# A change to a kernel

A Trainium2 kernel in raw Bass. Each change is traced through the code before it is run; then its result is given, and at the end why.

## The inputs

The reference program's inputs, by name, type and shape:

~~~text
x: float32 [64, 32, 256]
ctx_512: float32 [64, 257, 64]
L0_xattn_Wq: float32 [256, 256]
L0_xattn_Wkv_expand: float32 [512, 64]
L0_xattn_Wout: float32 [256, 256]
L0_attn_g_norm: float32 [256]
L0_attn_Wq: float32 [256, 2048]
L0_attn_Wkv: float32 [256, 256]
L0_attn_Wout: float32 [2048, 256]
L0_attn_g_out: float32 [256]
L0_ffn_Wr: float32 [16, 256]
L0_ffn_br: float32 [16]
L0_ffn_W1: float32 [1024, 256]
L0_ffn_W2: float32 [256, 1024]
L1_xattn_Wq: float32 [2048, 256]
L1_xattn_w_kc_q: float32 [16, 128, 192]
L1_xattn_w_kc_kv: float32 [16, 128, 64]
L1_xattn_W_qr: float32 [16, 192, 64]
L1_xattn_W_kr: float32 [16, 64, 64]
L1_xattn_Wo: float32 [256, 2048]
L1_attn_Wq: float32 [16, 256, 16]
L1_attn_bq: float32 [16, 16]
L1_attn_Wk: float32 [4, 256, 16]
L1_attn_bk: float32 [4, 16]
L1_attn_Wv: float32 [4, 256, 16]
L1_attn_bv: float32 [4, 16]
L1_ffn_router_w: float32 [256, 8]
L1_ffn_gate_w: float32 [8, 256, 512]
L1_ffn_up_w: float32 [8, 256, 512]
L1_ffn_down_w: float32 [8, 512, 256]
~~~

## The kernel

This version passes the check below. Parts that the changes do not touch are left out, as marked.

~~~python
import concourse.bass as bass
from concourse import mybir
from contextlib import ExitStack
F32 = mybir.dt.float32
BF16 = mybir.dt.bfloat16
I32 = mybir.dt.int32
U32 = mybir.dt.uint32
ALU = mybir.AluOpType
ACT = mybir.ActivationFunctionType
X_AXIS = mybir.AxisListType.X
P = 128
BATCH, SEQ, DIM = 64, 32, 256
KEYS, CTX = 257, 64
TOKENS = BATCH * SEQ
TILES = TOKENS // P
TB = P // SEQ
KC = DIM // P
HEADS = 16
HD = DIM // HEADS
GROUPS = 4
PER = HEADS // GROUPS
DH = 128
# ... lines 23 to 39 left out
C_ONE = 2016
C_ALL = 2017
# ... lines 42 to 54 left out
def run_steps(engine, step, first, last, full_from, full_to, unroll=2, tiles=TILES):
# ... lines 56 to 69 left out
        self.nc, self.consts = nc, consts
# ... lines 71 to 92 left out
class RowNorm:
# ... lines 94 to 102 left out
    def __call__(self, link, x, out):
# ... lines 104 to 108 left out
        rstd = self.root(link)
# ... lines 110 to 135 left out
def wait_count(engine, semaphore, count):
    if not isinstance(count, int) or count > 0:
        engine.wait_ge(semaphore, count)
def small_attention(nc, name, scope, moments, x_sb, consts, ident, ident16, causal16, loaded, cross, w, ctx32=None, beside=None, background=None):
    sb, pb, sem = scope(name)
# ... lines 141 to 143 left out
    xnT = sb("xnT", [P, KC, P])
    srcT = sb("srcT", [kin, kchunks, TB, 4, SEQ])
    q_blocks = sb("q_blocks", [P, KC, TB, PER, SEQ])
    kT = sb("kT", [P, KC, P])
    v_blocks = [sb(f"v_blocks{u}", [P, TB * GROUPS, PER, HD]) for u in range(2)]
    scores_sb = sb("scores", [P, HEADS * SEQ])
    shifted = sb("shifted", [P, HEADS, SEQ])
    exps = sb("exps", [P, HEADS, SEQ])
    probs = sb("probs", [P, HEADS * SEQ])
    probsT = sb("probsT", [P, HEADS * SEQ])
# ... lines 154 to 156 left out
    oT = sb("oT", [P, KC, P])
    ps_T, ps_k = pb("ps_T"), pb("ps_k")
    ps_q, ps_v = pb("ps_q"), pb("ps_v")
    ps_scores = [pb("ps_scores0"), pb("ps_scores1")]
    ps_pT, ps_o = pb("ps_pT"), pb("ps_o")
    ps_out = ps_o
    vw = DIM if cross else GROUPS * HD
    xn_ready, turned, xnT_ready = sem("xn_ready"), sem("turned"), sem("xnT_ready")
    qk_made, v_made, q_ready, k_ready, v_ready = (sem(n) for n in ("qk_made", "v_made", "q_ready", "k_ready", "v_ready"))
    scores_made, scores_out, shifted_ready, exps_ready = (sem(n) for n in ("scores_made", "scores_out", "shifted_ready", "exps_ready"))
    probs_turned, probsT_ready = sem("probs_turned"), sem("probsT_ready")
    probs_ready, o_made, oT_ready, out_made, x_ready = (sem(n) for n in ("probs_ready", "o_made", "oT_ready", "out_made", "x_ready"))
    dve_roots, dve_s1, dve_s2 = (sem(n) for n in ("dve_roots", "dve_s1", "dve_s2"))
    with nc.Block() as block:
        @block.tensor
        def _(pe):
            for s, n in loaded:
                pe.wait_ge(s, n)
            def turn(t):
                pe.wait_ge(xn_ready, t + 1)
                for c in range(KC):
                    last = nc.tensor.transpose(ps_T[:, c * P:(c + 1) * P], xn[:, c * P:(c + 1) * P], ident)
                last.then_inc(turned, 1)
            def keys_queries(t):
                pe.wait_ge(xnT_ready, t + 1)
# ... lines 182 to 190 left out
            def values(t, half):
                wait_count(pe, v_ready, 2 * t + half)
                for n in range(2):
                    b = 2 * half + n
                    for c in range(kchunks):
                        last = nc.tensor.matmul(ps_v[:, n * DIM:n * DIM + vw], srcT[:, c, b, :, :].rearrange("p r k -> p (r k)"),
                                                w["v"][:, c, :], start=(c == 0), stop=(c == kchunks - 1))
                last.then_inc(v_made, 1)
            def scores(t):
                pe.wait_ge(q_ready, t + 1)
                pe.wait_ge(k_ready, t + 1)
                wait_count(pe, scores_out, t)
                for p in range(2):
                    nc.tensor.matmul(ps_scores[p][:, 0:256], ident16, causal16, start=True, stop=False, skip_group_check=True)
                    half = slice(64 * p, 64 * p + 64)
                    for m in range(KC):
                        for b in range(TB):
                            rows = slice(b * SEQ, (b + 1) * SEQ)
                            last = nc.tensor.matmul(ps_scores[p][rows, m * P:(m + 1) * P], kT[half, m, rows],
                                                    q_blocks[half, m, b, :, :].rearrange("p h q -> p (h q)"),
                                                    start=False, stop=True, skip_group_check=True)
                last.then_inc(scores_made, 1)
            def turn_probs(t):
                pe.wait_ge(probs_ready, t + 1)
# ... lines 215 to 217 left out
            def weigh(t, u):
                pe.wait_ge(v_ready, 2 * t + 2)
                pe.wait_ge(probsT_ready, t + 1)
                wait_count(pe, x_ready, t)
                for g in range(GROUPS):
                    m, p = g // 2, g % 2
                    half = slice(64 * p, 64 * p + 64)
                    for b in range(TB):
                        at = ((p * KC + m) * TB + b) * SEQ
                        last = nc.tensor.matmul(ps_o[half, m * P + b * SEQ:m * P + (b + 1) * SEQ],
                                                v_blocks[u][:, b * GROUPS + g, :, :].rearrange("p h d -> p (h d)"),
                                                probsT[:, at:at + SEQ], start=True, stop=True)
                last.then_inc(o_made, 1)
            def finish(t):
                pe.wait_ge(oT_ready, t + 1)
# ... lines 233 to 237 left out
                last.then_inc(out_made, 1)
# ... lines 239 to 261 left out
        def _(act):
            def turned_out(t):
                act.wait_ge(turned, t + 1)
                wait_count(act, v_made, 2 * t)
# ... lines 266 to 273 left out
                last.then_inc(xnT_ready, 1)
            def keys_out(t):
                act.wait_ge(qk_made, t + 1)
                if cross:
                    last = nc.scalar.copy(kT[:, :, :], ps_k[:, 0:DIM].rearrange("p (c t) -> p c t", c=KC))
                else:
                    for m in range(KC):
                        last = nc.scalar.activation(kT[:, m, :], ps_k[:, m * P:(m + 1) * P], ACT.Identity, bias=w["bk"][:, m:m + 1])
                last.then_inc(k_ready, 1)
            def values_out(t, u, half):
                act.wait_ge(v_made, 2 * t + half + 1)
                if half == 0:
                    wait_count(act, o_made, t - 1)
                for r in range(PER):
                    src = ps_v[:, :].rearrange("p (b n) -> p b n", b=2)[:, :, 0:vw]
                    if cross:
                        src = src.rearrange("p b (g r d) -> p b g r d", g=GROUPS, r=PER)[:, :, :, r, :]
                    else:
                        src = src.rearrange("p b (g d) -> p b g d", g=GROUPS)
                    dst = v_blocks[u][:, half * 8:(half + 1) * 8, r, :].rearrange("p (b g) d -> p b g d", b=2)
                    last = nc.scalar.activation(dst, src, ACT.Copy, scale=consts[:, C_RMASK + r:C_RMASK + r + 1])
                last.then_inc(v_ready, 1)
            def probsT_out(t):
                act.wait_ge(probs_turned, t + 1)
                nc.scalar.copy(probsT[:, :], ps_pT[:, :]).then_inc(probsT_ready, 1)
            def outputs_out(t):
                act.wait_ge(o_made, t + 1)
                o_view = ps_o[:, 0:DIM].rearrange("p (c t) -> p c t", c=KC)
                if cross:
                    nc.scalar.copy(oT[:, :, :], o_view).then_inc(oT_ready, 1)
                else:
                    for m in range(KC):
                        last = nc.scalar.activation(oT[:, m, :], o_view[:, m, :], ACT.Identity, bias=w["bv"][:, m:m + 1])
                    last.then_inc(oT_ready, 1)
            def exponentials(t):
                act.wait_ge(shifted_ready, t + 1)
                nc.scalar.activation(exps[:, :, :], shifted[:, :, :], ACT.Exp).then_inc(exps_ready, 1)
            for s, n in loaded:
                act.wait_ge(s, n)
            def step(i, u, live):
                if live(-1):
                    probsT_out(i - 1)
                if live(1):
                    keys_out(i + 1)
                if live(0):
                    exponentials(i)
                if live(-1):
                    outputs_out(i - 1)
                if live(1):
                    values_out(i + 1, 1 - u, 0)
                    values_out(i + 1, 1 - u, 1)
# ... lines 325 to 328 left out
        def _(dve):
# ... lines 330 to 333 left out
            def queries_out(t):
                dve.wait_ge(qk_made, t + 1)
                for m in range(KC):
                    src = ps_q[:, m * P:(m + 1) * P].rearrange("p (b q) -> p b q", b=TB)
                    mask = consts[:, C_QMASK:C_QMASK + PER]
                    src = src.unsqueeze(2).to_broadcast([P, TB, PER, SEQ])
                    mask = mask.unsqueeze(1).unsqueeze(3).to_broadcast([P, TB, PER, SEQ])
                    if cross:
                        last = nc.vector.tensor_tensor(q_blocks[:, m, :, :, :], src, mask, ALU.mult)
                    else:
                        last = None
                        for b in range(TB):
                            last = nc.vector.scalar_tensor_tensor(
                                out=q_blocks[:, m, b, :, :], in0=src[:, b, :, :], scalar=w["bq"][:, m:m + 1],
                                in1=mask[:, b, :, :], op0=ALU.add, op1=ALU.mult)
                last.then_inc(q_ready, 1)
            def softmax_tail(t):
                dve.wait_ge(exps_ready, t + 1)
                s2.tile(t)
                s2(nc.vector.reduce_sum(total[:, :], exps[:, :, :], axis=X_AXIS))
                s2(nc.vector.reciprocal(inverse[:, :], total[:, :]))
                s2.end()
                wait_count(dve, probs_turned, t)
                nc.vector.tensor_tensor(probs[:, :].rearrange("p (h k) -> p h k", h=HEADS), exps[:, :, :],
                                        inverse[:, :].unsqueeze(2).to_broadcast([P, HEADS, SEQ]), ALU.mult).then_inc(probs_ready, 1)
            def residual(t):
                dve.wait_ge(out_made, t + 1)
                nc.vector.tensor_tensor(row(x_sb, t), row(x_sb, t), ps_out[:, 0:DIM], ALU.add).then_inc(x_ready, 1)
                dve.wait_ge(x_ready, t + 1)
                moments.take(t, row(x_sb, t))
            def softmax_head(t):
                dve.wait_ge(scores_made, t + 1)
                for p in range(2):
                    last = nc.vector.transpose(scores_sb[:, p * 256:(p + 1) * 256], ps_scores[p][:, 0:256])
                last.then_inc(scores_out, 1)
                dve.wait_ge(scores_out, t + 1)
                s1.tile(t)
                view = scores_sb[:, :].rearrange("p (h k) -> p h k", h=HEADS)
                s1(nc.vector.reduce_max(top[:, :], view, axis=X_AXIS))
                nc.vector.tensor_tensor(shifted[:, :, :], view, top[:, :].unsqueeze(2).to_broadcast([P, HEADS, SEQ]),
                                        ALU.subtract).then_inc(shifted_ready, 1)
                s1.end()
            def normalise(t):
                wait_count(dve, turned, t)
                moments.apply(t, row(x_sb, t), xn[:, :]).then_inc(xn_ready, 1)
            def step(i, u, live):
                if live(0):
                    softmax_head(i)
                if live(1):
                    queries_out(i + 1)
                if live(2):
                    normalise(i + 2)
                if live(0):
                    softmax_tail(i)
                if live(-1):
                    residual(i - 1)
            run_steps(dve, step, -2, TILES, 2, TILES - 3)
def shared_key_attention(nc, name, scope, moments, x_sb, consts, ident, loaded, wq, wkv, wo, g_out):
    sb, pb, sem = scope(name)
# ... lines 393 to 426 stand in the diff
        @block.tensor
        def _(pe):
            for semaphore, n in loaded:
                pe.wait_ge(semaphore, n)
            def queries(t, u, g):
                if g == 0:
                    pe.wait_ge(s["xnT_ready"], t + 1)
                wait_count(pe, s["q_ready"], 4 * t + g - 1)
                for h in range(PER):
                    head = PER * g + h
                    for c in range(KC):
                        last = nc.tensor.matmul(ps_q[g % 2][:, h * P:(h + 1) * P], wq[:, c, head * DH:(head + 1) * DH],
                                                xnT[u][:, c, :], start=(c == 0), stop=(c == KC - 1))
# ... lines 440 to 515 stand in the diff
        @block.scalar
        def _(act):
            for semaphore, n in loaded:
# ... lines 519 to 545 stand in the diff
            def step(i, u, live):
# ... lines 547 to 561 stand in the diff
        @block.gpsimd
        def _(pool):
            def step(i, u, live):
# ... lines 565 to 578 stand in the diff
            moments.roots(dve, s["dve_roots"], EPS_LN2, 1.0 + LN_EPS)
            def normalise(t):
                moments.apply(t, row(x_sb, t), xn[:, :]).then_inc(s["xn_ready"], 1)
            def normalise_keys(t):
                dve.wait_ge(s["k_sum_ready"], t + 1)
                k_link.tile(t)
# ... lines 585 to 598 stand in the diff
                tail.tile(t)
                tail(nc.vector.reduce_sum(total[:, :], exps[:, :, :], axis=X_AXIS))
# ... lines 601 to 607 stand in the diff
                out_link.tile(t)
                out_link(out_norm(out_link, ps_out[:, 0:DIM], out_normed[:, :]))
                out_link(nc.vector.tensor_tensor(out_scaled[:, :], out_normed[:, :], g_out[:, :], ALU.mult))
                nc.vector.tensor_tensor(row(x_sb, t), row(x_sb, t), out_scaled[:, :], ALU.add).then_inc(s["x_ready"], 1)
                out_link.end()
                dve.wait_ge(s["x_ready"], t + 1)
# ... lines 614 to 626 stand in the diff
def block_routed_ffn(nc, name, scope, moments, x_sb, consts, ident, loaded, wr, br, w1, w2, sel16, background=None):
    sb, pb, sem = scope(name)
    blocks, top_k, chunks = 16, 4, 8
    xn = sb("xn", [P, DIM])
    xnT = sb("xnT", [P, KC, P])
    logits = sb("logits", [P, blocks])
    above = sb("above", [P, blocks, blocks])
    level = sb("level", [P, blocks, blocks])
    tied = sb("tied", [P, blocks, blocks])
    beaten = sb("beaten", [P, blocks, blocks])
    rank = sb("rank", [P, blocks])
    mask = sb("mask", [P, blocks])
    maskT = sb("maskT", [blocks, P], BF16)
    hidden = [sb(f"hidden{u}", [P, chunks, P]) for u in range(2)]
    masked = [sb(f"masked{u}", [P, chunks, P]) for u in range(2)]
    ps_T, ps_router, ps_out = pb("ps_T"), pb("ps_router"), pb("ps_out")
    ps_h = [pb("ps_h0"), pb("ps_h1")]
    ps_mask = pb("ps_mask", 1024)
    names = ("xn_ready turned xnT_ready logits_made mask_ready mask_turned maskT_ready h_made h_ready spread masked_ready "
             "out_made x_ready dve_roots dve_router").split()
    s = {n: sem(n) for n in names}
    with nc.Block() as block:
        if background:
            block.sync(background)
        @block.tensor
        def _(pe):
            for semaphore, n in loaded:
                pe.wait_ge(semaphore, n)
            def turn(t):
                pe.wait_ge(s["xn_ready"], t + 1)
                for c in range(KC):
                    last = nc.tensor.transpose(ps_T[:, c * P:(c + 1) * P], xn[:, c * P:(c + 1) * P], ident)
                last.then_inc(s["turned"], 1)
            def route(t):
                pe.wait_ge(s["xnT_ready"], t + 1)
                for c in range(KC):
                    last = nc.tensor.matmul(ps_router[:, 0:blocks], xnT[:, c, :], wr[:, c, :], start=(c == 0), stop=(c == KC - 1))
                last.then_inc(s["logits_made"], 1)
            def turn_mask(t):
                pe.wait_ge(s["mask_ready"], t + 1)
                nc.tensor.transpose(ps_router[0:blocks, P:2 * P], mask[:, :], ident).then_inc(s["mask_turned"], 1)
            def up(t):
                for half in range(2):
                    wait_count(pe, s["h_ready"], 2 * t + half - 1)
                    for j in range(chunks // 2):
                        f = half * chunks // 2 + j
                        for c in range(KC):
                            last = nc.tensor.matmul(ps_h[half][:, j * P:(j + 1) * P], w1[:, c, f * P:(f + 1) * P], xnT[:, c, :],
                                                    start=(c == 0), stop=(c == KC - 1))
# ... lines 676 to 683 left out
            def down(t, u):
                pe.wait_ge(s["masked_ready"], t + 1)
                wait_count(pe, s["x_ready"], t)
                for f in range(chunks):
                    last = nc.tensor.matmul(ps_out[:, 0:DIM], masked[u][:, f, :], w2[:, f, :], start=(f == 0), stop=(f == chunks - 1))
                last.then_inc(s["out_made"], 1)
# ... lines 690 to 703 left out
        def _(act):
            def maskT_out(t):
                act.wait_ge(s["mask_turned"], t + 1)
                nc.scalar.copy(maskT[:, :], ps_router[0:blocks, P:2 * P]).then_inc(s["maskT_ready"], 1)
# ... lines 708 to 713 left out
            def turned_out(t):
                act.wait_ge(s["turned"], t + 1)
                nc.scalar.copy(xnT[:, :, :], ps_T[:, 0:DIM].rearrange("p (c t) -> p c t", c=KC)).then_inc(s["xnT_ready"], 1)
# ... lines 717 to 725 left out
        def _(dve):
# ... lines 727 to 730 left out
            def normalise(t):
                wait_count(dve, s["turned"], t)
                moments.apply(t, row(x_sb, t), xn[:, :]).then_inc(s["xn_ready"], 1)
# ... lines 734 to 747 left out
            def apply_mask(t, u):
                dve.wait_ge(s["h_ready"], 2 * t + 2)
                dve.wait_ge(s["spread"], t + 1)
                nc.vector.tensor_tensor(masked[u][:, :, :].rearrange("p f t -> p (f t)"), ps_mask[:, :],
                                        hidden[u][:, :, :].rearrange("p f t -> p (f t)"), ALU.mult).then_inc(s["masked_ready"], 1)
            def residual(t):
                dve.wait_ge(s["out_made"], t + 1)
                nc.vector.tensor_tensor(row(x_sb, t), row(x_sb, t), ps_out[:, 0:DIM], ALU.add).then_inc(s["x_ready"], 1)
                dve.wait_ge(s["x_ready"], t + 1)
# ... lines 757 to 769 left out
def fold_weights(nc, name, scope, consts, ident, loaded, raw, a_w, b_w, lastT, last_roped, diag):
    sb, pb, sem = scope(name)
# ... lines 772 to 783 left out
    with nc.Block() as block:
        @block.gpsimd
        def _(pool):
# ... lines 787 to 794 left out
            nc.gpsimd.tensor_tensor(last_cos[:, :], kv[:, :], cos, ALU.mult).then_inc(s["last_products"], 1)
            nc.gpsimd.tensor_tensor(last_sin[:, low], kv[:, high], sin[:, low], ALU.mult).then_inc(s["last_products"], 1)
            nc.gpsimd.tensor_tensor(last_sin[:, high], kv[:, low], sin[:, high], ALU.mult).then_inc(s["last_products"], 1)
            pool.wait_ge(s["last_products"], 3)
            for n in range(2):
                nc.gpsimd.tensor_tensor(last_twice[:, n, :], last_cos[:, :], last_sin[:, :], ALU.add).then_inc(s["last_ready"], 1)
# ... lines 801 to 866 left out
        def _(act):
# ... lines 868 to 872 left out
            nc.scalar.copy(lastT[:, :], ps_last[:, 0:BATCH]).then_inc(s["last_out"], 1)
def latent_attention(nc, name, scope, moments, x_sb, consts, ident, ctx_d, last_roped, a_w, b_w, lastT, diag, background=None):
    sb, pb, sem = scope(name)
# ... lines 876 to 878 left out
    xnT = sb("xnT", [P, KC, P])
    qT = [sb(f"qT{u}", [P, TB, HEADS // 2, SEQ]) for u in range(2)]
# ... lines 881 to 884 left out
    kT = [sb(f"kT{u}", [P, TB, KEYS]) for u in range(2)]
# ... lines 886 to 893 left out
    ps_scores = pb("ps_scores", 2048)
    ps_t = [pb("ps_t0"), pb("ps_t1")]
    ps_o, ps_m = pb("ps_o"), pb("ps_m")
# ... lines 897 to 900 left out
    with nc.Block() as block:
# ... lines 902 to 915 left out
        def _(pool):
# ... lines 917 to 920 left out
            def step(t, u, live):
# ... lines 922 to 934 left out
                nc.gpsimd.tensor_tensor(kv[u][:, :, :, :, :].rearrange("p b j n d -> p (b j) n d"),
                                        kv_cos[:, :, :].rearrange("p b (j d) -> p (b j) d", j=2).unsqueeze(2).to_broadcast(twice),
                                        kv_sin[:, :, :, :].rearrange("p b j d -> p (b j) d").unsqueeze(2).to_broadcast(twice),
                                        ALU.add).then_inc(s["kv_ready"], 1)
            run_steps(pool, step, 0, TILES - 1, 2, TILES - 1)
        @block.tensor
        def _(pe):
            def turn(t):
                pe.wait_ge(s["xn_ready"], t + 1)
                wait_count(pe, s["k_out"], 2 * t)
                wait_count(pe, s["x_ready"], t - 2)
                for c in range(KC):
                    last = nc.tensor.transpose(ps_m[:, c * P:(c + 1) * P], xn[:, c * P:(c + 1) * P], ident)
                last.then_inc(s["turned"], 1)
            def queries(t, part):
                if part == 0:
                    pe.wait_ge(s["xnT_ready"], t + 1)
# ... lines 952 to 958 left out
                last.then_inc(s["q_made"], 1)
            def keys(t, u, part):
                pe.wait_ge(s["kv_ready"], t + 1)
                for b in range(2):
                    for j in range(2):
                        last = nc.tensor.transpose(ps_m[:, (2 * b + j) * P:(2 * b + j + 1) * P],
                                                   kv[u][:, 2 * part + b, j, :, :].rearrange("p n d -> p (n d)"), ident)
                last.then_inc(s["k_turned"], 1)
# ... lines 967 to 973 left out
            def finish(t):
# ... lines 975 to 978 left out
                last.then_inc(s["out_made"], 1)
            def scores(t, u, b):
                if b == 0:
                    pe.wait_ge(s["q_out"], 2 * t + 2)
                    pe.wait_ge(s["k_out"], 2 * t + 2)
                for k in range(blocks):
                    wait_count(pe, s["exps_ready"], 4 * (TB * t + b) - 3 + k)
                    rows = slice(64 * (k % 2), 64 * (k % 2) + 64)
                    last = nc.tensor.matmul(ps_scores[:, 512 * k:512 * k + KEYS],
                                            qT[u][rows, b, 4 * (k // 2):4 * (k // 2) + 4, :].rearrange("p m q -> p (m q)"),
                                            kT[u][rows, b, :], start=True, stop=True)
                last.then_inc(s["scores_made"], 1)
            def turn_exps(n, v):
                pe.wait_ge(s["exps_ready"], 4 * n + 4)
# ... lines 993 to 995 left out
                nc.tensor.transpose(ps_o[0:blocks, DIM:DIM + P], exps[v][:, :, KEYS - 1], ident).then_inc(s["last_turned"], 1)
                for j in range(2):
# ... lines 998 to 1000 left out
                    last.then_inc(s[f"turned{j}"], 1)
            def weigh(n, v, t_par, diag_count, b, is_last):
                if is_last:
                    pe.wait_ge(s["ctx_ready"], n)
                else:
                    pe.wait_ge(s["last_out"], n + 2)
                for j in range(2):
                    pe.wait_ge(s[f"out{j}"], n + 1)
                if b == 0:
                    pe.wait_ge(s[f"diag_in{t_par}"], diag_count)
                nc.tensor.matmul(ps_o[:, 0:DIM], lastT_exps[v][:, :], diag[t_par][:, b, :], start=True, stop=False,
                                 skip_group_check=True)
                for k in range(blocks):
                    for j in range(2):
                        last = nc.tensor.matmul(ps_o[:, k * CTX:(k + 1) * CTX], expsT[v][j][:, k, :], kv[t_par][:, b, j, 0, :],
                                                start=False, stop=(j == 1), skip_group_check=True)
                last.then_inc(s["weighed"], 1)
            def step(t, u, live):
                for b in range(TB):
# ... lines 1020 to 1046 left out
                    if b == 1 and live(-1):
                        if live(1):
                            pe.wait_ge(s["q_out"], 2 * t + 4)
                        else:
                            wait_count(pe, s["x_ready"], t - 1)
# ... lines 1052 to 1065 left out
        def _(act):
            def exponentials(t, b, k):
# ... lines 1068 to 1070 left out
                nc.scalar.activation(exps[v][:, k, :], ps_scores[:, 512 * k:512 * k + KEYS], ACT.Exp, bias=top[:, k:k + 1],
                                     accum_out=total[v][:, k:k + 1]).then_inc(s["exps_ready"], 1)
            def turned_out(t):
                act.wait_ge(s["turned"], t + 1)
                nc.scalar.copy(xnT[:, :, :], ps_m[:, 0:DIM].rearrange("p (c t) -> p c t", c=KC)).then_inc(s["xnT_ready"], 1)
            def queries_out(t, u, part):
                act.wait_ge(s["q_made"], 2 * t + part + 1)
                nc.scalar.copy(qT[u][:, :, 4 * part:4 * part + 4, :].rearrange("p b m q -> p m b q"),
                               ps_m[:, :].rearrange("p (m b q) -> p m b q", m=4, b=TB)).then_inc(s["q_out"], 1)
            def keys_out(t, u, part):
                if part == 0:
                    nc.scalar.copy(kT[u][:, :, KEYS - 1], lastT[:, bass.ds(t * TB, TB)])
                act.wait_ge(s["k_turned"], 2 * t + part + 1)
                nc.scalar.copy(kT[u][:, 2 * part:2 * part + 2, 0:nkeys], ps_m[:, :].rearrange("p (b n) -> p b n", b=2))\
                  .then_inc(s["k_out"], 1)
# ... lines 1086 to 1089 left out
            def exps_out(n, v):
                act.wait_ge(s["turned1"], n + 1)
                nc.scalar.copy(expsT[v][1][:, :, :], ps_t[1][:, :].rearrange("p (k q) -> p k q", k=blocks)).then_inc(s["out1"], 1)
# ... lines 1093 to 1114 left out
        def _(dve):
            moments.roots(dve, s["dve_roots"], EPS_LN)
            def normalise(t):
                wait_count(dve, s["turned"], t)
                moments.apply(t, row(x_sb, t), xn[:, :]).then_inc(s["xn_ready"], 1)
            def maxima(n):
                dve.wait_ge(s["scores_made"], n + 1)
                view = ps_scores[:, :].rearrange("p (k n) -> p k n", k=blocks)[:, :, 0:KEYS]
                nc.vector.tensor_reduce(top[:, :], view, X_AXIS, ALU.max, negate=True).then_inc(s["top_ready"], 1)
            def exps_out(n, v):
                dve.wait_ge(s["last_turned"], n + 1)
                nc.vector.tensor_copy(lastT_exps[v][:, :], ps_o[0:blocks, DIM:DIM + P]).then_inc(s["last_out"], 1)
# ... lines 1127 to 1136 left out
            def residual(t):
                dve.wait_ge(s["out_made"], t + 1)
                nc.vector.tensor_tensor(row(x_sb, t), row(x_sb, t), ps_m[:, 0:DIM], ALU.add).then_inc(s["x_ready"], 1)
                dve.wait_ge(s["x_ready"], t + 1)
# ... lines 1141 to 1154 left out
EXPERTS, INNER = 8, 512
SLOTS = TILES + EXPERTS - 1
def route_tokens(nc, name, scope, moments, x_sb, consts, ident, loaded, router_w, xn_all, best_prob, position, slot_expert, sorted_x):
    sb, pb, sem = scope(name)
    flat = TILES * EXPERTS
    xn = sb("xn", [P, DIM])
    xnT = sb("xnT", [P, KC, P])
    ones = sb("ones", [P, P])
    logits, exps, denominator, prob, score, own, counts, sum_a, sum_b, rows = (
        sb(n, [P, TILES, EXPERTS]) for n in "logits exps denominator prob score own counts sum_a sum_b rows".split())
# ... lines 1165 to 1170 left out
    ps_T, ps_logits, ps_before, ps_counts = pb("ps_T"), pb("ps_logits"), pb("ps_before"), pb("ps_counts")
    names = "xn_ready turned xnT_ready xn_kept logits_made logits_out exps_ready chosen counted placed ones_ready dve_roots dve_route scattered".split()
    s = {n: sem(n) for n in names}
    with nc.Block() as block:
        @block.tensor
        def _(pe):
            for semaphore, n in loaded:
                pe.wait_ge(semaphore, n)
            def step(t, u, live):
                pe.wait_ge(s["xn_ready"], t + 1)
                for c in range(KC):
                    last = nc.tensor.transpose(ps_T[:, c * P:(c + 1) * P], xn[:, c * P:(c + 1) * P], ident)
                last.then_inc(s["turned"], 1)
                pe.wait_ge(s["xnT_ready"], t + 1)
# ... lines 1185 to 1190 left out
            pe.wait_ge(s["ones_ready"], 1)
            chosen = own[:, :, :].rearrange("p t e -> p (t e)")
            nc.tensor.matmul(ps_before[:, 0:flat], consts[:, C_BEFORE:C_BEFORE + P], chosen, start=True, stop=True)
            nc.tensor.matmul(ps_counts[:, 0:flat], ones[:, :], chosen, start=True, stop=True).then_inc(s["counted"], 1)
        @block.scalar
        def _(act):
            def step(t, u, live):
                act.wait_ge(s["turned"], t + 1)
                nc.scalar.copy(xnT[:, :, :], ps_T[:, 0:DIM].rearrange("p (c t) -> p c t", c=KC)).then_inc(s["xnT_ready"], 1)
                nc.scalar.copy(row(xn_all, t), xn[:, :]).then_inc(s["xn_kept"], 1)
            run_steps(act, step, 0, TILES - 1, 0, TILES - 1, 1)
            act.wait_ge(s["logits_out"], TILES)
            nc.scalar.activation(exps[:, :, :], logits[:, :, :], ACT.Exp, scale=-1.0).then_inc(s["exps_ready"], 1)
        @block.vector
        def _(dve):
            nc.vector.memset(ones[:, :], 1.0).then_inc(s["ones_ready"], 1)
# ... lines 1207 to 1209 left out
            def step(t, u, live):
                if live(1):
                    wait_count(dve, s["xn_kept"], t + 1)
                    moments.apply(t + 1, row(x_sb, t + 1), xn[:, :]).then_inc(s["xn_ready"], 1)
# ... lines 1214 to 1221 left out
            dve.wait_ge(s["exps_ready"], 1)
# ... lines 1223 to 1270 left out
def expert_ffn(nc, name, scope, ident, loaded, gate_w, up_w, down_w, slot_expert, sorted_x, sorted_y):
    sb, pb, sem = scope(name)
# ... lines 1273 to 1284 left out
    with nc.Block() as block:
# ... lines 1286 to 1342 left out
        def _(act):
            def step(j, u, live):
# ... lines 1345 to 1348 left out
                if live(1):
                    act.wait_ge(s["x_turned"], j + 2)
                    nc.scalar.copy(xT[1 - u][:, :, :], ps_x[:, 0:DIM].rearrange("p (c t) -> p c t", c=KC)).then_inc(s["xT_ready"], 1)
                if live(-1):
# ... lines 1353 to 1355 left out
                    nc.scalar.copy(y_out[1 - u][:, :], ps_y[:, 0:DIM]).then_inc(s["y_ready"], 1)
            run_steps(act, step, -1, SLOTS, 3, SLOTS - 2, 2, SLOTS)
        @block.vector
        def _(dve):
            def step(j, u, live):
# ... lines 1361 to 1363 left out
                if live(0):
                    dve.wait_ge(s["silu_ready"], j + 1)
                    dve.wait_ge(s["lifted"], j + 1)
                    nc.vector.tensor_tensor(hidden[:, :], silu[:, :], ps_u[u][:, :], ALU.mult).then_inc(s["hidden_ready"], 1)
            run_steps(dve, step, 0, SLOTS, 1, SLOTS - 1, 2, SLOTS)
def combine(nc, name, scope, x_sb, best_prob, position, sorted_y, out):
    sb, pb, sem = scope(name)
# ... lines 1371 to 1375 left out
    with nc.Block() as block:
# ... lines 1377 to 1382 left out
        def _(dve):
            for t in range(TILES):
                dve.wait_ge(got[t], 16)
                nc.vector.scalar_tensor_tensor(out=x_sb[:, t, :], in0=y_in[:, t, :], scalar=best_prob[:, t:t + 1],
                                               in1=x_sb[:, t, :], op0=ALU.mult, op1=ALU.add).then_inc(added, 1)
# ... lines 1388 to 1393 left out
def program(nc, d, out):
# ... lines 1395 to 1400 left out
    with outer:
        def scope(name, stack=outer):
            def sb(n, shape, dt=F32):
                return stack.enter_context(nc.sbuf_tensor(f"{name}_{n}", shape, dt))
            def pb(n, width=512, dt=F32):
                return stack.enter_context(nc.psum_tensor(f"{name}_{n}", [P, width], dt))
# ... lines 1407 to 1412 left out
        sb, pb, sem = scope("all")
        x_sb = sb("x", [P, TILES, DIM])
        consts = sb("consts", [P, C_ALL])
# ... lines 1416 to 1662 left out
~~~

## The check

Each version is built for the chip and then run in the instruction-level simulator with its race detector on. The run must end, and the outputs must be finite and agree with the reference within bounds. A version can fail by a data race, a semaphore race, a deadlock, NaN or inf, wrong values, a read of memory that it has not written, or a refusal by the build. The simulator fills memory that was never written with NaN and refuses most reads of bytes that still belong to an earlier tile. The race detector takes semaphore waits and drains, with what follows from them, as order. Queue order serves between TensorE's matmuls and transposes, except in the row-tile case below; on another engine it does not order a compute instruction's write after an earlier compute instruction's read, whatever the distance. It also counts as data races, when nothing orders them, two engines on one PSUM bank and 32-partition quadrant, reads included; two matmuls from different row tiles of one tiling mode into one bank and quadrant; and two Pool instructions in which different Q7 cores both read or both write the same 16 partitions, the cores being counted from each operand's start partition. A wait on an engine's compute instruction covers its earlier compute instructions. Most reads of SBUF or PSUM bytes last written under another tensor's name are refused, padding included.

## Change 1, to the kernel above

~~~diff
--- before.py
+++ after.py
@@ -393,34 +393,35 @@
     out_norm = RowNorm(nc, sb, "out_norm", consts, EPS_LN)
     xn = sb("xn", [P, DIM])
     xnT = [sb(f"xnT{u}", [P, KC, P]) for u in range(2)]
-    xn4T = sb("xn4T", [P, KC, TB, 4, SEQ])
-    qT = sb("qT", [P, GROUPS, TB, PER, SEQ])
-    qT_squared = sb("qT_squared", [P, GROUPS, TB, PER, SEQ])
+    qT = sb("qT", [P, TB, GROUPS, PER * SEQ])
+    qT_squared = sb("qT_squared", [P, TB, GROUPS, PER * SEQ])
+    ones = sb("ones", [P, SEQ])
     k_squared = sb("k_squared", [P, DH])
     k_work = sb("k_work", [P, 8])
     k_sum = sb("k_sum", [P, 1])
     k_root = Root(nc, k_work)
     k_norm = sb("k_norm", [P, DH])
-    kT = [sb(f"kT{u}", [P, P]) for u in range(2)]
-    v4 = [sb(f"v4{u}", [P, TB, DH]) for u in range(2)]
+    kT = sb("kT", [P, P])
+    v = [sb(f"v{u}", [P, DH]) for u in range(2)]
+    norms = sb("norms", [P, HEADS, SEQ])
+    scores_sb = sb("scores", [P, HEADS, SEQ])
     q_work = sb("q_work", [P, 8 * HEADS])
     q_root = Root(nc, q_work, HEADS)
     scaled = sb("scaled", [P, HEADS, SEQ])
     exps = sb("exps", [P, HEADS, SEQ])
     probs = sb("probs", [P, HEADS * SEQ])
-    probsT = sb("probsT", [P, GROUPS, TB, SEQ])
+    probsT = sb("probsT", [P, HEADS * SEQ])
     total = sb("total", [P, HEADS])
     inverse = sb("inverse", [P, HEADS])
-    oT = sb("oT", [P, PER, GROUPS, P])
+    oT = sb("oT", [P, HEADS, TB, SEQ])
     out_normed = sb("out_normed", [P, DIM])
     out_scaled = sb("out_scaled", [P, DIM])
-    ps_T, ps_k, ps_v = pb("ps_T"), pb("ps_k"), pb("ps_v")
+    ps_T, ps_kv = pb("ps_T"), pb("ps_kv")
+    ps_k, ps_v, ps_kT = ps_kv[:, 0:DH], ps_kv[:, DH:2 * DH], ps_kv[:, 2 * DH:2 * DH + P]
     ps_q = [pb("ps_q0"), pb("ps_q1")]
-    ps_scores, ps_o, ps_out = pb("ps_scores"), pb("ps_o"), pb("ps_out")
-    ps_norms = ps_T[:, DIM:DIM + HEADS]
-    ps_kT = ps_k[:, DH:DH + P]
-    names = ("xn_ready turned xnT_ready k_made k_sum_ready k_normed k_turned kT_ready v_made v_ready q_made q_ready "
-             "squares_ready scores_made scaled_ready exps_ready probs_ready o_made oT_ready out_made x_ready "
+    ps_norms, ps_scores, ps_o, ps_out = pb("ps_norms"), pb("ps_scores"), pb("ps_o"), pb("ps_out")
+    names = ("xn_ready turned xnT_ready ones_ready kv_made k_sum_ready k_normed k_turned kT_ready q_made q_ready "
+             "squares_ready scores_made scores_out scaled_ready exps_ready probs_ready o_made oT_ready out_made x_ready "
              "dve_roots dve_k dve_q dve_tail dve_out").split()
     s = {n: sem(n) for n in names}
     with nc.Block() as block:
@@ -440,76 +441,60 @@
                 last.then_inc(s["q_made"], 1)
             def turn(t):
                 pe.wait_ge(s["xn_ready"], t + 1)
-                wait_count(pe, s["scaled_ready"], t - 1)
                 for c in range(KC):
                     last = nc.tensor.transpose(ps_T[:, c * P:(c + 1) * P], xn[:, c * P:(c + 1) * P], ident)
                 last.then_inc(s["turned"], 1)
-            def keys(t, u):
+            def keys_values(t, u):
                 pe.wait_ge(s["xnT_ready"], t + 1)
                 wait_count(pe, s["kT_ready"], t)
                 for c in range(KC):
-                    last = nc.tensor.matmul(ps_k[:, 0:DH], xnT[u][:, c, :], wkv[:, c, 0:DH], start=(c == 0), stop=(c == KC - 1))
-                last.then_inc(s["k_made"], 1)
+                    last = nc.tensor.matmul(ps_kv[:, 0:2 * DH], xnT[u][:, c, :], wkv[:, c, :], start=(c == 0), stop=(c == KC - 1))
+                last.then_inc(s["kv_made"], 1)
             def turn_keys(t):
                 pe.wait_ge(s["k_normed"], t + 1)
                 nc.tensor.transpose(ps_kT, k_norm[:, :], ident).then_inc(s["k_turned"], 1)
-            def values(t):
-                wait_count(pe, s["v_ready"], t)
+            def scores(t):
+                pe.wait_ge(s["kT_ready"], t + 1)
+                pe.wait_ge(s["q_ready"], 4 * t + 4)
+                wait_count(pe, s["scores_out"], t)
                 for b in range(TB):
-                    for c in range(KC):
-                        last = nc.tensor.matmul(ps_v[:, b * DH:(b + 1) * DH], xn4T[:, c, b, :, :].rearrange("p r k -> p (r k)"),
-                                                wkv[:, c, DH:2 * DH], start=(c == 0), stop=(c == KC - 1))
-                last.then_inc(s["v_made"], 1)
-            def scores(t, u, g, more):
-                if g == 0:
-                    pe.wait_ge(s["kT_ready"], t + 1)
-                    wait_count(pe, s["scaled_ready"], t)
-                    if more:
-                        pe.wait_ge(s["xnT_ready"], t + 2)
-                pe.wait_ge(s["squares_ready"], 4 * t + g + 1)
+                    rows = slice(b * SEQ, (b + 1) * SEQ)
+                    nc.tensor.matmul(ps_scores[rows, :], kT[:, rows], qT[:, b, :, :].rearrange("p g n -> p (g n)"),
+                                     start=True, stop=True)
+                pe.wait_ge(s["squares_ready"], 4 * t + 4)
                 for b in range(TB):
-                    at = g * TB + b
-                    nc.tensor.matmul(ps_scores[:, at * SEQ:(at + 1) * SEQ], qT[:, g, b, :, :].rearrange("p h q -> p (h q)"),
-                                     kT[u][:, b * SEQ:(b + 1) * SEQ], start=True, stop=True)
-                    last = nc.tensor.matmul(ps_norms[:, at:at + 1], qT_squared[:, g, b, :, :].rearrange("p h q -> p (h q)"),
-                                            ones, start=True, stop=True)
+                    rows = slice(b * SEQ, (b + 1) * SEQ)
+                    last = nc.tensor.matmul(ps_norms[rows, :], ones[:, :], qT_squared[:, b, :, :].rearrange("p g n -> p (g n)"),
+                                            start=True, stop=True)
                 last.then_inc(s["scores_made"], 1)
-            def weigh(t, u, r):
-                if r == 0:
-                    pe.wait_ge(s["v_ready"], t + 1)
+            def weigh(t, u, b):
+                if b == 0:
                     pe.wait_ge(s["probs_ready"], t + 1)
-                wait_count(pe, s["oT_ready"], 4 * t + r)
-                rows = slice(SEQ * r, SEQ * (r + 1))
-                for b in range(TB):
-                    last = nc.tensor.matmul(ps_o[:, :].rearrange("p (g b q) -> p g b q", g=GROUPS, b=TB)[:, :, b, :],
-                                            v4[u][rows, b, :], probsT[rows, :, b, :], start=True, stop=True)
-                last.then_inc(s["o_made"], 1)
+                wait_count(pe, s["oT_ready"], 4 * t + b)
+                rows = slice(SEQ * b, SEQ * (b + 1))
+                nc.tensor.matmul(ps_o[:, :], v[u][rows, :], probsT[rows, :], start=True, stop=True).then_inc(s["o_made"], 1)
             def finish(t):
                 wait_count(pe, s["x_ready"], t)
-                for r in range(PER):
-                    pe.wait_ge(s["oT_ready"], 4 * t + r + 1)
-                    for g in range(GROUPS):
-                        last = nc.tensor.matmul(ps_out[:, 0:DIM], oT[:, r, g, :], wo[:, PER * g + r, :],
-                                                start=(r == 0 and g == 0), stop=(r == PER - 1 and g == GROUPS - 1))
+                pe.wait_ge(s["oT_ready"], 4 * t + 4)
+                for h in range(HEADS):
+                    last = nc.tensor.matmul(ps_out[:, 0:DIM], oT[:, h, :, :].rearrange("p b q -> p (b q)"), wo[:, h, :],
+                                            start=(h == 0), stop=(h == HEADS - 1))
                 last.then_inc(s["out_made"], 1)
-            ones = consts[:, C_ONE:C_ONE + 1]
+            pe.wait_ge(s["ones_ready"], 1)
             def step(i, u, live):
                 for g in range(GROUPS):
                     if live(0):
                         queries(i, u, g)
-                    if live(1) and g == 0:
+                    if live(0) and g == 2:
+                        turn_keys(i)
+                    if live(1) and g == 2:
                         turn(i + 1)
-                    if live(1) and g == 2:
-                        keys(i + 1, 1 - u)
-                    if live(0) and g >= 1:
-                        scores(i, u, g - 1, live(1))
                     if live(-1):
                         weigh(i - 1, 1 - u, g)
                 if live(1):
-                    values(i + 1)
-                    turn_keys(i + 1)
-                if live(0):
-                    scores(i, u, GROUPS - 1, live(1))
+                    keys_values(i + 1, 1 - u)
+                if live(0):
+                    scores(i)
                 if live(-1):
                     finish(i - 1)
             run_steps(pe, step, -1, TILES, 2, TILES - 2)
@@ -519,27 +504,21 @@
                 act.wait_ge(semaphore, n)
             def queries_out(t, g):
                 act.wait_ge(s["q_made"], 4 * t + g + 1)
-                nc.scalar.copy(qT[:, g, :, :, :].rearrange("p b h q -> p h b q"),
+                nc.scalar.copy(qT[:, :, g, :].rearrange("p b (h q) -> p h b q", h=PER),
                                ps_q[g % 2][:, :].rearrange("p (h b q) -> p h b q", h=PER, b=TB)).then_inc(s["q_ready"], 1)
             def turned_out(t, u):
                 act.wait_ge(s["turned"], t + 1)
-                nc.scalar.copy(xnT[u][:, :, :], ps_T[:, 0:DIM].rearrange("p (c t) -> p c t", c=KC))
-                for c in range(KC):
-                    last = nc.scalar.copy(xn4T[:, c, :, :, :], ps_T[:, c * P:(c + 1) * P].rearrange("p (b k) -> p b k", b=TB)
-                                          .unsqueeze(2).to_broadcast([P, TB, 4, SEQ]))
-                last.then_inc(s["xnT_ready"], 1)
-            def key_sums(t):
-                act.wait_ge(s["k_made"], t + 1)
-                nc.scalar.activation(k_squared[:, :], ps_k[:, 0:DH], ACT.Square, accum_out=k_sum[:, :]).then_inc(s["k_sum_ready"], 1)
-            def keys_out(t, u):
+                nc.scalar.copy(xnT[u][:, :, :], ps_T[:, 0:DIM].rearrange("p (c t) -> p c t", c=KC)).then_inc(s["xnT_ready"], 1)
+            def values_out(t, u):
+                act.wait_ge(s["kv_made"], t + 1)
+                nc.scalar.copy(v[u][:, :], ps_v)
+                nc.scalar.activation(k_squared[:, :], ps_k, ACT.Square, accum_out=k_sum[:, :]).then_inc(s["k_sum_ready"], 1)
+            def keys_out(t):
                 act.wait_ge(s["k_turned"], t + 1)
-                nc.scalar.copy(kT[u][:, :], ps_kT).then_inc(s["kT_ready"], 1)
-            def outputs_out(t, r):
-                act.wait_ge(s["o_made"], 4 * t + r + 1)
-                nc.scalar.copy(oT[:, r, :, :], ps_o[:, :].rearrange("p (g t) -> p g t", g=GROUPS)).then_inc(s["oT_ready"], 1)
-            def values_out(t, u):
-                act.wait_ge(s["v_made"], t + 1)
-                nc.scalar.copy(v4[u][:, :, :], ps_v[:, :].rearrange("p (b d) -> p b d", b=TB)).then_inc(s["v_ready"], 1)
+                nc.scalar.copy(kT[:, :], ps_kT).then_inc(s["kT_ready"], 1)
+            def outputs_out(t, b):
+                act.wait_ge(s["o_made"], 4 * t + b + 1)
+                nc.scalar.copy(oT[:, :, b, :], ps_o[:, :].rearrange("p (h q) -> p h q", h=HEADS)).then_inc(s["oT_ready"], 1)
             def exponentials(t):
                 act.wait_ge(s["scaled_ready"], t + 1)
                 nc.scalar.activation(exps[:, :, :], scaled[:, :, :], ACT.Exp).then_inc(s["exps_ready"], 1)
@@ -547,15 +526,14 @@
                 for g in range(GROUPS):
                     if live(0):
                         queries_out(i, g)
-                    if live(1) and g == 0:
+                    if live(0) and g == 2:
+                        keys_out(i)
+                    if live(1) and g == 2:
                         turned_out(i + 1, 1 - u)
-                    if live(1) and g == 2:
-                        key_sums(i + 1)
                     if live(-1):
                         outputs_out(i - 1, g)
                 if live(1):
                     values_out(i + 1, 1 - u)
-                    keys_out(i + 1, 1 - u)
                 if live(0):
                     exponentials(i)
             run_steps(act, step, -1, TILES, 2, TILES - 2)
@@ -565,14 +543,14 @@
                 for g in range(GROUPS):
                     if live(0):
                         pool.wait_ge(s["q_ready"], 4 * i + g + 1)
-                        flat = qT[:, g, :, :, :].rearrange("p b h q -> p (b h q)")
-                        nc.gpsimd.tensor_tensor(qT_squared[:, g, :, :, :].rearrange("p b h q -> p (b h q)"), flat, flat,
-                                                ALU.mult).then_inc(s["squares_ready"], 1)
+                        nc.gpsimd.tensor_tensor(qT_squared[:, :, g, :], qT[:, :, g, :], qT[:, :, g, :], ALU.mult)\
+                          .then_inc(s["squares_ready"], 1)
             run_steps(pool, step, 0, TILES - 1, 0, TILES - 1, 1)
         @block.vector
         def _(dve):
             k_link, q_link = (Link(dve, s["dve_k"], Root.LINKS + 1),
                                   Link(dve, s["dve_q"], Root.LINKS + 4))
+            nc.vector.memset(ones[:, :], 1.0).then_inc(s["ones_ready"], 1)
             tail, out_link = Link(dve, s["dve_tail"], 3), Link(dve, s["dve_out"], RowNorm.LINKS + 2)
             for semaphore, n in loaded:
                 dve.wait_ge(semaphore, n)
@@ -585,14 +563,17 @@
                 k_link(nc.vector.tensor_scalar(k_work[:, 0:1], k_sum[:, :], eps_l2, None, ALU.add))
                 rstd = k_root(k_link)
                 k_link.end()
-                nc.vector.tensor_scalar(k_norm[:, :], ps_k[:, 0:DH], rstd, 256.0, ALU.mult, ALU.mult).then_inc(s["k_normed"], 1)
+                nc.vector.tensor_scalar(k_norm[:, :], ps_k, rstd, 256.0, ALU.mult, ALU.mult).then_inc(s["k_normed"], 1)
             def softmax_head(t):
-                dve.wait_ge(s["scores_made"], 4 * t + 4)
+                dve.wait_ge(s["scores_made"], t + 1)
+                nc.vector.transpose(norms[:, :, :].rearrange("p h q -> p (h q)"), ps_norms[:, :])
+                nc.vector.transpose(scores_sb[:, :, :].rearrange("p h q -> p (h q)"), ps_scores[:, :]).then_inc(s["scores_out"], 1)
+                dve.wait_ge(s["scores_out"], t + 1)
                 q_link.tile(t)
-                q_link(nc.vector.tensor_scalar(q_work[:, 0:HEADS], ps_norms, 256.0, eps_l2, ALU.mult, ALU.add))
+                q_link(nc.vector.tensor_scalar(q_work[:, 0:HEADS], norms[:, :, 0], 256.0, eps_l2, ALU.mult, ALU.add))
                 rstd = q_root(q_link)
-                nc.vector.tensor_tensor(scaled[:, :, :], ps_scores[:, :].rearrange("p (h k) -> p h k", h=HEADS),
-                                        rstd.unsqueeze(2).to_broadcast([P, HEADS, SEQ]), ALU.mult).then_inc(s["scaled_ready"], 1)
+                nc.vector.tensor_tensor(scaled[:, :, :], scores_sb[:, :, :], rstd.unsqueeze(2).to_broadcast([P, HEADS, SEQ]),
+                                        ALU.mult).then_inc(s["scaled_ready"], 1)
                 q_link.end()
             def softmax_tail(t):
                 dve.wait_ge(s["exps_ready"], t + 1)
@@ -601,7 +582,7 @@
                 tail(nc.vector.reciprocal(inverse[:, :], total[:, :]))
                 tail(nc.vector.tensor_tensor(probs[:, :].rearrange("p (h k) -> p h k", h=HEADS), exps[:, :, :],
                                              inverse[:, :].unsqueeze(2).to_broadcast([P, HEADS, SEQ]), ALU.mult))
-                nc.vector.transpose(probsT[:, :, :, :].rearrange("p g b q -> p (g b q)"), probs[:, :]).then_inc(s["probs_ready"], 1)
+                nc.vector.transpose(probsT[:, :], probs[:, :]).then_inc(s["probs_ready"], 1)
                 tail.end()
             def residual(t):
                 dve.wait_ge(s["out_made"], t + 1)
@@ -614,13 +595,14 @@
                 moments.take(t, row(x_sb, t))
             eps_l2 = consts[:, C_LN + EPS_L2:C_LN + EPS_L2 + 1]
             def step(i, u, live):
+                if live(0):
+                    softmax_head(i)
+                if live(2):
+                    normalise(i + 2)
+                if live(0):
+                    softmax_tail(i)
                 if live(1):
                     normalise_keys(i + 1)
-                if live(2):
-                    normalise(i + 2)
-                if live(0):
-                    softmax_head(i)
-                    softmax_tail(i)
                 if live(-1):
                     residual(i - 1)
             run_steps(dve, step, -2, TILES, 2, TILES - 3)
~~~

### Trace

1. The diff in order.
- Buffers: `xn4T` goes. `qT` and `qT_squared` become [P, TB, GROUPS, 128]. `ones` [P,32], `norms` and `scores_sb` are new. `kT` is single, `v` is double, `probsT` is flat, and `oT` is [P,16,4,32].
- PSUM: `ps_k`, `ps_v` and `ps_kT` share `ps_kv`; `ps_norms` has its own bank.
- Semaphores: `k_made`, `v_made` and `v_ready` go; `kv_made`, `ones_ready` and `scores_out` come.
- TensorE: `turn` loses its `scaled_ready` wait. `keys_values`, `scores`, `weigh`, `finish` and the step order are new.
- ScalarE: `values_out` copies v and squares k; `keys_out` moves to g == 2 of step i.
- Pool: squares through a [P,4,128] view.
- VectorE: memset of `ones`, two transposes, reads of `norms[:, :, 0]`. The step becomes head(i), normalise(i+2), tail(i), normalise_keys(i+1), residual(i-1).

2. PSUM size and bank contents. The banks are T, kv, q0, q1, norms, scores, o and out, eight in all. `ps_kv` uses 384 of 512 fp32 columns. A 256-column matmul and 512-column outputs each fit one bank. SBUF drops `xn4T` (4 KiB), shrinks `v`, and adds two 2 KiB tiles, so growth is small.

3. Who touches `ps_kv`, and in what order? `keys_values(t)` gives `kv_made`. ScalarE reads `ps_v`, then `ps_k`, and the second read gives `k_sum_ready`. VectorE reads `ps_k` after `dve.wait_ge(s["k_sum_ready"], t + 1)` and gives `k_normed`. `turn_keys(t)` waits for that and writes `ps_kT`; `keys_out` reads it after `k_turned`. The next `keys_values` has `wait_count(pe, s["kT_ready"], t)`. The bank passes from engine to engine with a wait at each handover.

4. `ps_T` after the removed `scaled_ready` wait. Norms no longer lie there. The remaining reader is `turned_out(t)`, and `keys_values(t)` waits `xnT_ready >= t + 1` at the end of step t-1, before `turn(t + 1)` in step t. Ordered.

5. Row tiles in `weigh`. `v[u][rows, :]` starts at partition 0, 32, 64 or 96, and all four write bank `ps_o`. The Trainium skill's PSUM page says different row tiles may not access one bank together. Between b-1 and b stands `wait_count(pe, s["oT_ready"], 4 * t + b)`, and ScalarE gives that only after `o_made`. For t = 0, b = 1 the wait is 1, met after b = 0 has been written and copied. No overlap. The score and norm matmuls have K = 128 and outputs at 32b, so they sit in distinct quadrants.

6. Removed `v_ready`. `weigh(t)` waits `probs_ready`. That follows `scores(t)`, which waited `kT_ready >= t + 1`; ScalarE's `keys_out(t)` comes after `values_out(t)`. The v data is therefore covered. Its overwrite two tiles later waits on a `kv_made` given after the earlier weigh.

7. `xn`: one buffer, written by `normalise(t)` on VectorE and read by `turn(t)` on TensorE. What holds `normalise(t + 1)` until `turn(t)` has read? The printed body is only `moments.apply(t, row(x_sb, t), xn[:, :]).then_inc(s["xn_ready"], 1)`. The other layers write `wait_count(dve, s["turned"], t)` or a wait on `xn_kept` before the same call; this one has none. `moments.apply` receives no semaphore for the reader; `moments.roots` was given `dve_roots`, VectorE's own. So the order must come from neighbours in `step`.

8. The old neighbour: at step i, `normalise_keys(i + 1)` came first and waited `k_sum_ready >= i + 2`. That followed the keys matmul, which needed `xnT_ready`, which needed `turned >= i + 2`. `normalise(i + 2)` was thus safe, from step -1 on.

9. The new order by trips, with `run_steps(dve, step, -2, TILES, 2, TILES - 3)`.
- Step -2: only live(2), so `normalise(0)` writes `xn` and `xn_ready` goes to 1.
- Step -1: live(0) is false, so `softmax_head` is skipped. live(2) is true, so `normalise(1)` writes `xn`. `normalise_keys(0)`, with `k_sum_ready >= 1`, comes only afterwards.
- TensorE at its step -1: `pe.wait_ge(s["xn_ready"], 1)`, then two transposes read `xn`. `turned` goes to 1.
- VectorE passes no wait on TensorE or its consequences between `normalise(0)` and `normalise(1)`. The write of tile 1 and the transposes' reads are unordered.

10. Do later trips repeat it? Step 0: `softmax_head(0)` waits `scores_made >= 1`. TensorE step 0 issues `turn(1)` at g == 2 and `scores(0)` at the end, so `normalise(2)` follows the read. Step 7 has head(7) covering `turn(8)` before `normalise(9)`. The last normalise, at step TILES-3, is covered likewise. The hole is the single prologue trip at step -1.

11. Could `loaded` or the root work close it? Those waits precede the steps and concern inputs or VectorE itself; none can depend on `turn(0)`, which needs `xn_ready` from step -2. The body of `apply` is left out, but its arguments carry neither `turned` nor anything derived from it.

12. Deadlock. TensorE step 0: `turn_keys(0)` needs `k_normed` 1 from VectorE step -1; that needs `k_sum_ready` 1 from ScalarE step -1. `keys_values(1)` needs `kT_ready` 1 from ScalarE g == 2 of step 0, available after `turn_keys(0)`. `scores(0)` needs `q_ready` 4 and `squares_ready` 4, both reachable. Step 1's `weigh(0, ., 0)` needs `probs_ready` 1 from VectorE step 0, whose exponentials follow `values_out(1)`. No cycle appears, so the run reaches the racing accesses.

13. Other reuse. `qT` is rewritten only after `q_made` of tile i+1, behind `scores(i)`, which waited for all squares. `scores_out` sits on the second transpose and covers the `norms` one. `k_norm` is rewritten after `k_sum_ready` of the next tile, behind `turn_keys`. `ones` is guarded by `ones_ready`.

14. Layout. `ps_scores` holds [b k, h q]; 32x32 block transposes give [b q, h k]. `norms[:, :, 0]` gives one value per (b q, h), since all 32 rows of `ones` yield the same sum. `probsT` [b k, h q] against `v` rows gives [d, h q], and `oT[:, h]` meets `wo[:, h, :]`. Values are consistent.

15. Weighing: one fault stands, certain on every schedule as a missing order. `normalise(1)` overwrites `xn` with nothing ordering it after `turn(0)`. It lies in the layer's first trips, ahead of anything numeric. The forecast is a report of a write-after-read data race on `xn`; the residual doubt is the unseen body of `apply`.

Verdict before the run: it fails with a data race (chance of passing: 4 in 100).

### Result

The version failed with a data race.

~~~text
RaceCondition: Single-core race (core 0)
WRITE(attn0_xn) without proper synchronization with prior op WRITE(attn0_xn) which is DVE instruction #284, but this WRITE is only synchronized with DVE instructions through #283.
Prior Instruction I-1850 : DVE TensorScalarPtr wait:S[attn0_dve_roots]>=14 out=[dt.float32@attn0_xn_set:[[256, 128], [1, 256]]] in=[dt.float32@all_x_set:[[4096, 128], [1, 256]], dt.float32@all_moments_set:[[32, 128], [1, 1]], dt.float32@all_moments_work_set+112:[[128, 128], [1, 1]]] op0=AluOpType.subtract reverse0=False op1=AluOpType.mult reverse1=False apply_transpose=False is_tensor_scalar_addr=False is_scalar_tensor_tensor=False is_tensor_tensor_scan=False negate_second_output=False  update:S[attn0_xn_ready]++1
Current Instruction I-1851 : DVE TensorScalarPtr out=[dt.float32@attn0_xn_set:[[256, 128], [1, 256]]] in=[dt.float32@all_x_set+256:[[4096, 128], [1, 256]], dt.float32@all_moments_set+2:[[32, 128], [1, 1]], dt.float32@all_moments_work_set+113:[[128, 128], [1, 1]]] op0=AluOpType.subtract reverse0=False op1=AluOpType.mult reverse1=False apply_transpose=False is_tensor_scalar_addr=False is_scalar_tensor_tensor=False is_tensor_tensor_scan=False negate_second_output=False  update:S[attn0_xn_ready]++1
~~~

## Trying a fix

Step 9 found it: I-1850 is `normalise(0)`, DVE #284, and I-1851, reading `all_x` at +256, is `normalise(1)`, ordered only through #283. The detector names the second write to `attn0_xn`; the read by `turn(0)` is equally unordered. `normalise` must wait for `turned >= t`.

~~~diff
--- before.py
+++ after.py
@@ -557,4 +557,5 @@
             moments.roots(dve, s["dve_roots"], EPS_LN2, 1.0 + LN_EPS)
             def normalise(t):
+                wait_count(dve, s["turned"], t)
                 moments.apply(t, row(x_sb, t), xn[:, :]).then_inc(s["xn_ready"], 1)
             def normalise_keys(t):
~~~

`turned >= 1` follows `turn(0)`, which itself waited for `xn_ready >= 1`, so both the read and the first write precede `normalise(1)`. The new wait closes no cycle: TensorE's step -1 needs only `xn_ready` from VectorE's step -2, and in later trips `scores_made` already implies the count. No buffer or semaphore is added. The remaining risk is a fault in the rewritten layer hidden behind this early report; the other handovers, recounted, hold. Chance of passing: 91 in 100.

The patched version passed the check.

The pass confirms the forecast: no deadlock and no hidden second fault showed; the patched version was not run on a chip. The patch cures the fault and keeps the whole change. It gives up the overlap of `normalise(1)` with `turn(0)`, which one `xn` cannot safely allow; from VectorE step 0 on, `scores_made` already implies the count. The other printed layers guard their rewrite of `xn`, so no further place needs mending.

## Why change 1 failed

The deciding rule, from the check and the message, is that queue order alone does not order these VectorE accesses. The protection was `normalise_keys(i + 1)` ahead of `normalise(i + 2)`. A chip meets the same gap: `turn(0)` can read `xn` during the overwrite, and the Trainium skill's "The Big Picture" page calls unsynchronised concurrent access a real hazard (not run). No harm from the write pair alone is shown.

The trace in hindsight. The forecast of a data race on `xn` was right. Step 9 decided it, and step 8 names the lost protection correctly.

Step 15 is false in "a write-after-read data race on `xn`": the message pairs two VectorE writes. The transposes' reads that step 9 follows are a second victim of the same missing wait. Step 14 is false in "all 32 rows of `ones`": `ones` is [P, SEQ], 128 rows and 32 columns, and the columns give the equal output rows. Step 2 is false in "growth is small": per partition the layer drops 4 KiB with `xn4T`, 3 KiB with `v4` becoming `v` and 512 bytes with the single `kT`, and adds 4 KiB for `norms` and `scores_sb` and 128 bytes for `ones`, so its SBUF use shrinks by 3456 bytes.

Steps 11 and 15 left a doubt over the left-out body of `moments.apply`; the message settles it, since the second write carries no wait and is ordered with VectorE's instructions only through #283. The patched version's pass bears out the absence of deadlock argued in step 12.

To carry over. When a change reorders calls in a pipelined step, list for each single buffer which neighbour's wait ordered its rewrite, and run the prologue trips where `live` skips the new neighbour. Test the rewrite against the earlier write on the same engine as well as against the other engine's reads.
